# A change to a kernel

A Trainium2 kernel in raw Bass for eight cores. Each change is traced through the code before it is run; then its result is given, and at the end why.

## The inputs

From the reference program:

~~~python
kernel_name = 'mk_metaformer_d1_conv_nchw512_r2_3c65c9'
~~~

The reference program's inputs, by name, type and shape, before any split over the cores:

~~~text
x: float32 [8, 256, 32, 32]
L0_conv_wq: float32 [256, 256]
L0_conv_bq: float32 [256]
L0_conv_wk: float32 [256, 256]
L0_conv_bk: float32 [256]
L0_conv_wv: float32 [256, 256]
L0_conv_bv: float32 [256]
L0_conv_wo: float32 [256, 256]
L0_conv_bo: float32 [256]
L0_ffn_W_gate: float32 [256, 8]
L0_ffn_b_gate: float32 [8]
L0_ffn_W_thr: float32 [256, 1]
L0_ffn_b_thr: float32 [1]
L0_ffn_W_exp: float32 [8, 256, 256]
L0_ffn_b_exp: float32 [8, 256]
~~~

## The kernel

This version passes the check below. Parts that the changes do not touch are left out, as marked.

~~~python
from contextlib import ExitStack
import concourse.bass as bass
import concourse.mybir as mybir
from concourse.alu_op_type import AluOpType as ALU
F32 = mybir.dt.float32
F32R = mybir.dt.float32r
ACT = mybir.ActivationFunctionType
AX = mybir.AxisListType
CORES = 8
P = 128
C, SIDE = 256, 32
L = SIDE * SIDE
K2 = C // P
TILES = L // P
PAIRS = TILES // 2
HEADS, HD = 8, 32
E = 8
EPS_ATT = 1e-6
EPS_LN1 = 1e-6
EPS_LN2 = 1e-5
THRESHOLD = 0.25
NO_WEIGHT = 1e-30
GC = 10
WC = GC + E * C
CM = C + 2
STACK = 96
ROWS = E + 1
ACCS = 5
EXPERT_BANKS = 3
WARM_UP = 4
B_COLS = 3 * C + E + 1
B_ROW = 96
GATE_OPS = 8
GROUPS = [slice(0, GC + 2 * C)] + [slice(GC + 2 * g * C, GC + 2 * (g + 1) * C) for g in (1, 2, 3)]
PIECES = [(0, 0), (1, 0), (0, 1), (1, 1), (0, 2), (1, 2), (0, 3), (1, 3)]
DVE_PIECES = (0, 1, 2, 3, 4, 5)
def need(engine, semaphore, count):
    if count > 0:
        engine.wait_ge(semaphore, count)
def real(t):
    return 0 <= t < TILES
def pair(p):
    return slice(2 * p, 2 * p + 2)
def half(i):
    return slice(i * P, (i + 1) * P)
def build(nc, x_cm, x_tm, wk, wq, wv, wo, b_rows, b_value, w_gated, b_exp, out):
    ctx = ExitStack()
    with ctx:
        def sb(name, shape, dt=F32):
            return ctx.enter_context(nc.sbuf_tensor(name, shape, dt))
        def bank(name):
            return ctx.enter_context(nc.psum_tensor(name, [P, 512], F32))
        def sem(name):
            return ctx.enter_context(nc.semaphore(name))
        def f32(ap):
            return ap.bitcast(F32)
# ... lines 57 to 121 left out
        w_inv = sb("w_inv", [P, 2])
        w_scale = sb("w_scale", [P, 2, E])
        w_row = sb("w_row", [P, 4, ROWS])
        w_stack = sb("w_stack", [P, 2, STACK], F32R)
        w_turn = sb("w_turn", [STACK, 2, P], F32R)
        acc = sb("acc", [P, 2, C])
        acc_last = sb("acc_last", [P, 2, C])
        scaled = sb("scaled", [P, 2, 2, C])
        scaled7 = sb("scaled7", [P, 2, C])
# ... lines 131 to 139 left out
        turn_banks = banks[4:6]
        p_o, p_tq = banks[4], banks[5]
        p_xk, p_kv = banks[6], banks[7]
        p_tn, p_g = banks[6], banks[7]
        p_bkq, p_bog = banks[6], banks[7]
        p_ksum = banks[6][:, C:2 * C]
        p_sixth = banks[6][:, 0:C]
        mix_banks = (p_o, p_kv)
        G_EXP = GC + C + 2
        g_exp = p_g[:, G_EXP:G_EXP + E]
        g_sum = p_g[:, G_EXP + E:G_EXP + E + 1]
        chosen = p_g[:, G_EXP + 2 * E:G_EXP + 3 * E]
        w_sum = p_g[:, G_EXP + 3 * E:G_EXP + 3 * E + 1]
        def expert_bank(t, n):
            return expert_banks[(4 * t + n) % EXPERT_BANKS]
        def expert_columns(t, e):
            return expert_bank(t, (e - 1) // 2)[:, (e - 1) % 2 * C:((e - 1) % 2 + 1) * C]
        ld_w = [sem("ld_wk"), sem("ld_wq")]
        ld_wv, ld_wo, ld_b, ld_bv, ld_be = (sem(n) for n in ("ld_wv", "ld_wo", "ld_b", "ld_bv", "ld_be"))
        ld_e = [sem(f"ld_e{g}") for g in range(len(GROUPS))]
        cm_loaded = [sem(f"cm_loaded{p}") for p in range(PAIRS)]
        tm_loaded = [sem(f"tm_loaded{p}") for p in range(PAIRS)]
        y_stored = sem("y_stored")
        const_set, ones_set, pad_set = sem("const_set"), sem("ones_set"), sem("pad_set")
        w_mean_done, w_set_in = sem("w_mean_done"), sem("w_set_in")
        wo_mean, wo_set, bo_mean_set = sem("wo_mean"), sem("wo_set"), sem("bo_mean_set")
        bias_spread, bias_set = sem("bias_spread"), sem("bias_set")
        be_hi_set, be_set, we_hi_set = sem("be_hi_set"), sem("be_set"), sem("we_hi_set")
        we_lo_dve, we_lo_gp = sem("we_lo_dve"), sem("we_lo_gp")
        sums1_set, stats1_set, var1_set, rstd1_set = sem("sums1_set"), sem("stats1_set"), sem("var1_set"), sem("rstd1_set")
        shift1_set, mean1_set, n1_set, x_res_set = sem("shift1_set"), sem("mean1_set"), sem("n1_set"), sem("x_res_set")
        k_projected, k_t_set, k_exp_set, k_set = sem("k_projected"), sem("k_t_set"), sem("k_exp_set"), sem("k_set")
        keys_added, k_acc_step, k_fold_set = sem("keys_added"), sem("k_acc_step"), sem("k_fold_set")
        ksum_done, k_sum_set, xk_set, kv_done = sem("ksum_done"), sem("k_sum_set"), sem("xk_set"), sem("kv_done")
        kv_set, mix_done, mix_set = sem("kv_set"), sem("mix_done"), sem("mix_set")
        q_projected, q_t_set, q_exp_set, q_set = sem("q_projected"), sem("q_t_set"), sem("q_exp_set"), sem("q_set")
        q_dot_dve, q_dot_gp, den_set, den_e_set, z_set = (
            sem("q_dot_dve"), sem("q_dot_gp"), sem("den_set"), sem("den_e_set"), sem("z_set"))
        qz_dve, qz_gp, q_turned, q_turn_set = sem("qz_dve"), sem("qz_gp"), sem("q_turned"), sem("q_turn_set")
        attended, x2_set, power_set, rstd2_step = sem("attended"), sem("x2_set"), sem("power_set"), sem("rstd2_step")
        n_turned, n2_hi_set, n2_lo_set = sem("n_turned"), sem("n2_hi_set"), sem("n2_lo_set")
        gated, gate_step, thr_exp_set, g_exp_set = sem("gated"), sem("gate_step"), sem("thr_exp_set"), sem("g_exp_set")
        w_scale_set, w_set = sem("w_scale_set"), sem("w_set")
        experts_done, acc_step = sem("experts_done"), sem("acc_step")
        scaled_set, scaled7_set, b_term_set = sem("scaled_set"), sem("scaled7_set"), sem("b_term_set")
        pair_set, bias_sum_set, triple_set, y_set = sem("pair_set"), sem("bias_sum_set"), sem("triple_set"), sem("y_set")
        w_stack_step, w_turned, w_turn_set, be_done = (
            sem("w_stack_step"), sem("w_turned"), sem("w_turn_set"), sem("be_done"))
        last_step = sem("last_step")
        CONSTS = 8 + P // HD
        def flat(ap):
            return ap.rearrange("p k l -> p (k l)")
        def heads(ap):
            return ap.rearrange("p t (h d) -> p (t h) d", h=HEADS)
        block = ctx.enter_context(nc.Block())
        @block.sync
        def _(sp):
            def load_image(p):
                sp.dma_start(x_in[:, p].rearrange("p k l -> p (k l)"), x_cm[p]).then_inc(cm_loaded[p], 16)
            def load_tokens(p):
                sp.dma_start(x_tok[:, pair(p)].rearrange("p t c -> p (t c)"), x_tm[p]).then_inc(tm_loaded[p], 16)
            def load_experts(g):
                at = GROUPS[g]
                width = at.stop - at.start
                sp.dma_start(we_raw[:, :, at], w_gated[:, 2 * at.start:2 * at.stop].rearrange("p (k c) -> p k c", c=width)
                             ).then_inc(ld_e[g], 16)
            def load_projection(n, m):
                sp.dma_start(wkq_t[:, n], m).then_inc(ld_w[n], 16)
            load_projection(0, wk)
            load_image(0)
            load_tokens(0)
            load_image(1)
            load_tokens(1)
            load_image(2)
            load_tokens(2)
            load_image(3)
            load_projection(1, wq)
            load_tokens(3)
            load_experts(0)
            sp.dma_start(wo_raw[:, :, :], wo).then_inc(ld_wo, 16)
            load_experts(1)
            sp.dma_start(wv_t[:, :, :], wv).then_inc(ld_wv, 16)
            sp.dma_start(be_raw[:, :], b_exp).then_inc(ld_be, 16)
            load_experts(2)
            load_experts(3)
            for t in range(TILES - 1):
                sp.wait_ge(y_set, t + 1)
                sp.dma_start(out[t], y[:, t]).then_inc(y_stored, 16)
            sp.wait_ge(last_step, 10)
            sp.dma_start(out[TILES - 1], y[:, TILES - 1]).then_inc(y_stored, 16)
            sp.wait_ge(y_stored, 16 * TILES)
        @block.gpsimd
        def _(gp):
            gp.memset(b_pad[0:B_ROW, :], 0.0).then_inc(pad_set, 1)
            gp.memset(ident[:, :], 0.0).then_inc(const_set, 1)
            gp.wait_ge(const_set, 1)
            gp.affine_select(out=ident[:, :], in_=ident[:, :], compare_op=ALU.not_equal, fill=1.0, base=0,
                             pattern=[[-1, P]], channel_multiplier=1).then_inc(const_set, 1)
            gp.memset(neg_one[:, :], -1.0).then_inc(const_set, 1)
            gp.memset(neg_half[:, :], -0.5).then_inc(const_set, 1)
            gp.memset(zeros[:, :], 0.0).then_inc(const_set, 1)
            gp.memset(wo_c[:, :, C:CM], 0.0).then_inc(const_set, 1)
            gp.memset(f32(w_stack[:, :, :]), 0.0).then_inc(const_set, 1)
            gp.memset(mask[:, :, :], 0.0).then_inc(const_set, 1)
            gp.wait_ge(const_set, 8)
            for h in range(P // HD):
                at = slice(h * HD, (h + 1) * HD)
                gp.memset(mask[at, :, at], 1.0).then_inc(const_set, 1)
            gp.wait_ge(const_set, CONSTS)
            def scale_input(p):
                gp.wait_ge(stats1_set, 2 * p + 2)
                gp.tensor_scalar(var1[:, pair(p)], stats1[:, pair(p), 1], EPS_LN1, 1.0, ALU.add, ALU.mult).then_inc(var1_set, 1)
                gp.wait_ge(var1_set, p + 1)
                gp.tensor_tensor(rstd1[:, pair(p)], var1[:, pair(p)], neg_half[:, 0:2], ALU.pow).then_inc(rstd1_set, 1)
                gp.wait_ge(rstd1_set, p + 1)
                for t in (2 * p, 2 * p + 1):
                    gp.tensor_scalar(shift1[:, t:t + 1], stats1[:, t, 0:1], rstd1[:, t:t + 1], -1.0,
                                     ALU.mult, ALU.mult).then_inc(shift1_set, 1)
            def add_up_keys(p):
                gp.wait_ge(k_set, p + 1)
                if p > 1:
                    gp.wait_ge(k_acc_step, p - 1)
                gp.tensor_tensor(k_acc[:, :], k_o[:, pair(0)] if p == 1 else k_acc[:, :], k_o[:, pair(p)],
                                 ALU.add).then_inc(k_acc_step, 1)
            def fold_keys():
                gp.wait_ge(k_acc_step, PAIRS - 1)
                gp.tensor_tensor(k_fold[:, :], k_acc[:, 0], k_acc[:, 1], ALU.add).then_inc(k_fold_set, 1)
            def add_bias(p):
                if p == 0:
                    gp.wait_ge(bias_set, 2)
                gp.wait_ge(tm_loaded[p], 16)
                gp.tensor_tensor(x_res[:, pair(p)], x_tok[:, pair(p)], b_o.unsqueeze(1).to_broadcast([P, 2, C]),
                                 ALU.add).then_inc(x_res_set, 1)
            def experts_low(n):
                k, cols = PIECES[n][0], GROUPS[PIECES[n][1]]
                gp.wait_ge(we_hi_set, n + 1)
                gp.tensor_tensor(we_lo[:, k, cols], we_raw[:, k, cols], f32(we_hi[:, k, cols]),
                                 ALU.subtract).then_inc(we_lo_gp, 1)
            def dot_queries(p):
                gp.wait_ge(k_sum_set, 1)
                gp.wait_ge(q_set, p + 1)
                need(gp, den_set, p - 1)
                gp.tensor_tensor(q_dot[:, p % 2], q_o[:, pair(p)], k_sum[:, :].unsqueeze(1).to_broadcast([P, 2, C]),
                                 ALU.mult).then_inc(q_dot_gp, 1)
            def scale_queries(p):
                gp.wait_ge(z_set, p + 1)
                need(gp, q_turned, p - 1)
                gp.tensor_tensor(heads(qz[:, p % 2]), heads(q_o[:, pair(p)]),
                                 z[:, pair(p)].rearrange("p t h -> p (t h)").unsqueeze(2).to_broadcast([P, 2 * HEADS, HD]),
                                 ALU.mult).then_inc(qz_gp, 1)
            def scale_tokens(t):
                i = t % 4
                gp.wait_ge(power_set, t + 1)
                need(gp, w_scale_set, t - 3)
                gp.tensor_scalar(var2[:, i:i + 1], power[:, i:i + 1], 1.0 / C, EPS_LN2, ALU.mult, ALU.add).then_inc(rstd2_step, 1)
                gp.wait_ge(rstd2_step, 2 * t + 1)
                gp.tensor_tensor(rstd2[:, i:i + 1], var2[:, i:i + 1], neg_half[:, 0:1], ALU.pow).then_inc(rstd2_step, 1)
            def stack_weights(t):
                i, row = t % 2, w_row[:, t % 4]
                gp.wait_ge(w_set, t + 1)
                need(gp, w_turned, t - 1)
                gp.tensor_copy(w_stack[:, i, 0:ROWS], row).then_inc(w_stack_step, 1)
                gp.tensor_copy(w_stack[:, i, 64:64 + ROWS], row).then_inc(w_stack_step, 1)
                gp.wait_ge(w_stack_step, 3 * t + 1)
                gp.tensor_tensor(w_stack[:, i, 32:32 + ROWS], row, f32(w_stack[:, i, 0:ROWS]),
                                 ALU.subtract).then_inc(w_stack_step, 1)
            def add_pair(t):
                gp.wait_ge(scaled_set, 2 * t + 2)
                need(gp, bias_sum_set, t)
                gp.tensor_tensor(pair_sum[:, :], scaled[:, t % 2, 0], scaled[:, t % 2, 1], ALU.add).then_inc(pair_set, 1)
            def add_seventh(t):
                gp.wait_ge(scaled7_set, t + 1)
                gp.wait_ge(pair_set, t + 1)
                need(gp, triple_set, t)
                gp.tensor_tensor(bias_sum[:, :], pair_sum[:, :], scaled7[:, t % 2], ALU.add).then_inc(bias_sum_set, 1)
            def add_biases(t):
                gp.wait_ge(b_term_set, t + 1)
                gp.wait_ge(bias_sum_set, t + 1)
                need(gp, y_set, t)
                gp.tensor_tensor(triple[:, :], bias_sum[:, :], b_term[:, t % 2], ALU.add).then_inc(triple_set, 1)
            def finish(t):
                gp.wait_ge(acc_step, ACCS * (t + 1))
                gp.wait_ge(triple_set, t + 1)
                gp.tensor_tensor(y[:, t], acc[:, t % 2], triple[:, :], ALU.add).then_inc(y_set, 1)
            def step(s):
                if s > 0:
                    if real(s + 1):
                        scale_tokens(s + 1)
                    add_seventh(s - 1)
                stack_weights(s)
                if s == 1:
                    scale_queries(2)
                    dot_queries(3)
                if s == 3:
                    scale_queries(3)
                if s > 0:
                    add_biases(s - 1)
                    finish(s - 1)
                if s in (1, 3):
                    add_bias((s + 3) // 2)
                if s < TILES - 1:
                    add_pair(s)
# ... lines 342 to 362 left out
        def _(act):
            act.dma_start(b_pad[B_ROW:B_ROW + 1, :], b_rows).then_inc(ld_b, 16)
            act.dma_start(b_v[:, :], b_value).then_inc(ld_bv, 16)
            def projection_biases():
                act.wait_ge(bias_spread, 1)
                act.activation(b_kq1[:, :], p_bkq[:, :], ACT.Identity, bias=1.0).then_inc(bias_set, 1)
            def other_biases():
                act.wait_ge(bias_spread, 2)
                act.activation(b_og[:, :], p_bog[:, 0:C + E + 1], ACT.Copy).then_inc(bias_set, 1)
            def output_weights():
                act.wait_ge(ld_wo, 16)
                act.wait_ge(const_set, CONSTS)
                for k in range(K2):
                    act.activation(wo_c[:, k, 0:C], wo_raw[:, k], ACT.Copy, scale=-1.0 / C,
                                   accum_out=wo_c[:, k, C:C + 1]).then_inc(wo_mean, 1)
                for k in range(K2):
                    act.wait_ge(wo_mean, k + 1)
                    act.activation(wo_c[:, k, 0:C], wo_raw[:, k], ACT.Identity, bias=wo_c[:, k, C:C + 1]).then_inc(wo_set, 1)
            def output_bias():
                act.wait_ge(bias_set, 2)
                act.activation(bo_copy[:, :], b_o, ACT.Copy, scale=1.0 / C, accum_out=bo_mean[:, :]).then_inc(bo_mean_set, 1)
            def biases_high():
                act.wait_ge(ld_be, 16)
                act.activation(be_top[:, :], be_raw[:, :], ACT.Copy).then_inc(be_hi_set, 1)
                act.activation(be[0:64, :], be_raw[0:64, :], ACT.Copy).then_inc(be_hi_set, 1)
            def experts_high(n):
                k, g = PIECES[n]
                act.wait_ge(ld_e[g], 16)
                act.activation(we_hi[:, k, GROUPS[g]], we_raw[:, k, GROUPS[g]], ACT.Copy).then_inc(we_hi_set, 1)
            def normalise(p):
                act.wait_ge(shift1_set, 2 * p + 2)
                for t in (2 * p, 2 * p + 1):
                    act.activation(n1[:, t], x_tok[:, t], ACT.Identity, bias=shift1[:, t:t + 1],
                                   scale=rstd1[:, t:t + 1]).then_inc(n1_set, 1)
            def keys_exp(p):
                if p == 0:
                    act.wait_ge(const_set, CONSTS)
                act.wait_ge(k_t_set, 2 * p + 2)
                act.activation(flat(k_e[:, pair(p)]), k_banks[p][:, :], ACT.Exp, bias=neg_one[:, :]).then_inc(k_exp_set, 1)
            def queries_exp(p):
                act.wait_ge(q_t_set, 2 * p + 2)
                act.activation(flat(q_e[:, pair(p)]), q_banks[p][:, :], ACT.Exp,
                               bias=neg_one[:, :]).then_inc(q_exp_set, 1)
            def key_sums_out():
                act.wait_ge(ksum_done, 1)
                act.activation(k_sum[:, :], p_ksum, ACT.Copy).then_inc(k_sum_set, 1)
            def products_out():
                act.wait_ge(keys_added, PAIRS)
                act.activation(xk[:, :], p_xk[:, :], ACT.Copy).then_inc(xk_set, 1)
            def mix_out():
                for d in range(K2):
                    act.wait_ge(mix_done, d + 1)
                    act.activation(mix[:, d], mix_banks[d][:, 0:CM], ACT.Copy).then_inc(mix_set, 1)
            def queries_out(p):
                act.wait_ge(q_turned, p + 1)
                need(act, attended, 2 * (p - 1))
                act.activation(q_turn[:, p % 2].rearrange("p t k l -> p (t k l)"), p_tq[:, :], ACT.Copy).then_inc(q_turn_set, 1)
            def token_power(t):
                i = t % 4
                act.wait_ge(x2_set, 2 * t + 1)
                need(act, rstd2_step, 2 * (t - 4) + 1)
                act.activation(square[:, :], x2[:, i], ACT.Square, accum_out=power[:, i:i + 1]).then_inc(power_set, 1)
            def tokens_high(t):
                act.wait_ge(n_turned, t + 1)
                need(act, experts_done, 4 * (t - 1))
                act.activation(flat(n2_hi[:, t % 2]), p_tn[:, 0:C], ACT.Copy).then_inc(n2_hi_set, 1)
            def gate_exp(t):
                i = t % 2
                act.wait_ge(gate_step, GATE_OPS * t + 1)
                act.activation(thr_exp[:, i:i + 1], logit[:, i, E:E + 1], ACT.Exp, scale=-1.0).then_inc(thr_exp_set, 1)
                act.wait_ge(gate_step, GATE_OPS * t + 2)
                act.activation(g_exp, logit[:, i, 0:E], ACT.Exp, bias=neg_max[:, i:i + 1],
                               accum_out=g_sum).then_inc(g_exp_set, 1)
            def scale_pair(t):
                i = t % 2
                act.wait_ge(experts_done, 4 * t + 2)
                act.wait_ge(w_scale_set, t + 1)
                need(act, pair_set, t - 1)
                act.activation(scaled[:, i, 0], expert_columns(t, 3), ACT.Copy, scale=w_scale[:, i, 3:4]).then_inc(scaled_set, 1)
                act.activation(scaled[:, i, 1], expert_columns(t, 4), ACT.Copy, scale=w_scale[:, i, 4:5]).then_inc(scaled_set, 1)
            def scale_seventh(t):
                i = t % 2
                act.wait_ge(experts_done, 4 * t + 4)
                need(act, bias_sum_set, t - 1)
                act.activation(scaled7[:, i], expert_columns(t, 7), ACT.Copy, scale=w_scale[:, i, 7:8]).then_inc(scaled7_set, 1)
            def weights_out(t):
                act.wait_ge(w_turned, t + 1)
                need(act, be_done, t - 1)
                to_turn = p_tq if t == TILES - 1 else p_be
                act.activation(w_turn[:, t % 2], to_turn[0:STACK, 0:P], ACT.Copy).then_inc(w_turn_set, 1)
            def bias_out(t):
                act.wait_ge(be_done, t + 1)
                need(act, triple_set, t - 1)
                act.activation(b_term[:, t % 2], p_be[:, 0:C], ACT.Copy).then_inc(b_term_set, 1)
            def step(s):
                if s > 0:
                    weights_out(s - 1)
                    scale_seventh(s - 1)
                    gate_exp(s)
                if real(s + 1):
                    tokens_high(s + 1)
                if s % 2 == 0 and real(s + 2):
                    queries_out(s // 2 + 1)
                if s < TILES - 1:
                    scale_pair(s)
                if s > 0:
                    bias_out(s - 1)
                if real(s + 2):
                    token_power(s + 2)
                if s == TILES - 1:
                    weights_out(s)
            projection_biases()
            other_biases()
            keys_exp(0)
            normalise(0)
            normalise(1)
            keys_exp(1)
            normalise(2)
            keys_exp(2)
            experts_high(0)
            normalise(3)
            keys_exp(3)
            experts_high(1)
            experts_high(2)
            output_bias()
            experts_high(3)
            queries_exp(0)
            output_weights()
            products_out()
            key_sums_out()
            experts_high(4)
            experts_high(5)
            experts_high(6)
            queries_exp(1)
            queries_out(0)
            mix_out()
            experts_high(7)
            queries_exp(2)
            biases_high()
            token_power(0)
            tokens_high(0)
            token_power(1)
            gate_exp(0)
            queries_exp(3)
            for s in range(TILES):
                step(s)
        @block.vector
        def _(dve):
            def weights_in(n):
                dve.wait_ge(w_mean_done, n + 1)
                for k in range(K2):
                    dve.tensor_tensor(kq_w[n][:, k], turn_banks[n][:, 0:C], wkq_t[:, n, k], ALU.add).then_inc(w_set_in, 1)
            def biases_low():
                dve.wait_ge(be_hi_set, 1)
                dve.tensor_tensor(be[64:STACK, :], be_raw[64:STACK, :], f32(be_top[64:STACK, :]),
                                  ALU.subtract).then_inc(be_set, 1)
            def experts_low(n):
                k, cols = PIECES[n][0], GROUPS[PIECES[n][1]]
                dve.wait_ge(we_hi_set, n + 1)
                dve.tensor_tensor(we_lo[:, k, cols], we_raw[:, k, cols], f32(we_hi[:, k, cols]),
                                  ALU.subtract).then_inc(we_lo_dve, 1)
            def input_stats(p):
                dve.wait_ge(tm_loaded[p], 16)
                for t in (2 * p, 2 * p + 1):
                    dve.bn_stats(sums1[:, t], x_tok[:, t]).then_inc(sums1_set, 1)
                for t in (2 * p, 2 * p + 1):
                    dve.wait_ge(sums1_set, t + 1)
                    dve.bn_aggr(stats1[:, t], sums1[:, t]).then_inc(stats1_set, 1)
            def input_means():
                dve.wait_ge(bo_mean_set, 1)
                dve.wait_ge(stats1_set, TILES)
                dve.tensor_scalar(mean1[:, :], stats1[:, :, 0], bo_mean[:, :], None, ALU.add).then_inc(mean1_set, 1)
            def keys_out(p):
                if p == 0:
                    dve.wait_ge(bias_set, 1)
                dve.wait_ge(k_projected, 2 * p + 2)
                dve.wait_ge(rstd1_set, p + 1)
                for i in range(2):
                    t, at = 2 * p + i, slice(i * C, (i + 1) * C)
                    dve.scalar_tensor_tensor(k_banks[p][:, at], k_banks[p][:, at], rstd1[:, t:t + 1], b_kq1[:, 0:C],
                                             ALU.mult, ALU.add).then_inc(k_t_set, 1)
            def keys_map(p):
                dve.wait_ge(k_exp_set, p + 1)
                dve.scalar_tensor_tensor(flat(k_o[:, pair(p)]), flat(k_e[:, pair(p)]), 1.0, k_banks[p][:, :],
                                         ALU.min, ALU.max).then_inc(k_set, 1)
            def queries_in(p):
                dve.wait_ge(q_projected, 2 * p + 2)
                for i in range(2):
                    t, at = 2 * p + i, slice(i * C, (i + 1) * C)
                    dve.scalar_tensor_tensor(q_banks[p][:, at], q_banks[p][:, at], rstd1[:, t:t + 1],
                                             b_kq1[:, C:2 * C], ALU.mult, ALU.add).then_inc(q_t_set, 1)
            def queries_map(p):
                dve.wait_ge(q_exp_set, p + 1)
                dve.scalar_tensor_tensor(flat(q_o[:, pair(p)]), flat(q_e[:, pair(p)]), 1.0,
                                         q_banks[p][:, :],
                                         ALU.min, ALU.max).then_inc(q_set, 1)
            def dot_queries(p):
                dve.wait_ge(q_set, p + 1)
                dve.wait_ge(k_sum_set, 1)
                dve.tensor_tensor(q_dot[:, p % 2], q_o[:, pair(p)], p_ksum.unsqueeze(1).to_broadcast([P, 2, C]),
                                  ALU.mult).then_inc(q_dot_dve, 1)
            def denominator_sums(p):
                if p == 0:
                    dve.wait_ge(q_dot_dve, 1)
                else:
                    dve.wait_ge(q_dot_gp, p)
                dve.tensor_reduce(den[:, pair(p)].rearrange("p t h -> p (t h)"), heads(q_dot[:, p % 2]), AX.X,
                                  ALU.add).then_inc(den_set, 1)
            def invert_denominators(p):
                dve.wait_ge(den_set, p + 1)
                dve.tensor_scalar(den_e[:, pair(p)], den[:, pair(p)], EPS_ATT, None, ALU.add).then_inc(den_e_set, 1)
                dve.wait_ge(den_e_set, p + 1)
                dve.reciprocal(z[:, pair(p)], den_e[:, pair(p)]).then_inc(z_set, 1)
            def scale_queries(p):
                dve.wait_ge(z_set, p + 1)
                dve.tensor_tensor(heads(qz[:, p % 2]), heads(q_o[:, pair(p)]),
                                  z[:, pair(p)].rearrange("p t h -> p (t h)").unsqueeze(2).to_broadcast([P, 2 * HEADS, HD]),
                                  ALU.mult).then_inc(qz_dve, 1)
            def mask_kv():
                dve.wait_ge(kv_done, 1)
                dve.wait_ge(const_set, CONSTS)
                dve.tensor_tensor(flat(kv[:, :, :]), p_kv[:, 0:C], flat(mask[:, :, :]), ALU.mult).then_inc(kv_set, 1)
            def residual(t):
                dve.wait_ge(attended, t + 1)
                dve.wait_ge(x_res_set, t // 2 + 1)
                if t == 0:
                    dve.wait_ge(mean1_set, 1)
                need(dve, n_turned, t - 3)
                need(dve, w_stack_step, 3 * (t - 3))
                need(dve, power_set, t - 3)
                dve.scalar_tensor_tensor(x2[:, t % 4], p_o[:, 0:C], mean1[:, t:t + 1], x_res[:, t],
                                         ALU.subtract, ALU.add).then_inc(x2_set, 1)
                dve.tensor_tensor(w_row[:, t % 4, E:ROWS], mean1[:, t:t + 1], p_o[:, C:C + 1], ALU.subtract).then_inc(x2_set, 1)
            def tokens_low(t):
                dve.wait_ge(n2_hi_set, t + 1)
                dve.tensor_tensor(flat(n2_lo[:, t % 2]), p_tn[:, 0:C], f32(flat(n2_hi[:, t % 2])),
                                  ALU.subtract).then_inc(n2_lo_set, 1)
            def gate_logits(t):
                i = t % 2
                if t == 0:
                    dve.wait_ge(bias_set, 2)
                dve.wait_ge(gated, t + 1)
                dve.wait_ge(rstd2_step, 2 * t + 2)
                dve.scalar_tensor_tensor(logit[:, i], p_g[:, 0:E + 1], rstd2[:, t % 4:t % 4 + 1], b_g,
                                         ALU.mult, ALU.add).then_inc(gate_step, 1)
                dve.wait_ge(gate_step, GATE_OPS * t + 1)
                dve.tensor_reduce(neg_max[:, i:i + 1], logit[:, i, 0:E], AX.X, ALU.max, negate=True).then_inc(gate_step, 1)
            def gate_choice(t):
                i = t % 2
                at = slice(i, i + 1)
                dve.wait_ge(thr_exp_set, t + 1)
                dve.tensor_scalar(thr_den[:, at], thr_exp[:, at], 1.0, 1.0 / THRESHOLD, ALU.add, ALU.mult).then_inc(gate_step, 1)
                dve.wait_ge(gate_step, GATE_OPS * t + 3)
                dve.reciprocal(thr_inv[:, at], thr_den[:, at]).then_inc(gate_step, 1)
                dve.wait_ge(gate_step, GATE_OPS * t + 4)
                dve.wait_ge(g_exp_set, t + 1)
                dve.tensor_tensor(cut[:, at], g_sum, thr_inv[:, at], ALU.mult).then_inc(gate_step, 1)
                dve.wait_ge(gate_step, GATE_OPS * t + 5)
                dve.scalar_tensor_tensor(chosen, g_exp, cut[:, at], zeros[:, :], ALU.subtract, ALU.max,
                                         accum_out=w_sum).then_inc(gate_step, 1)
                dve.wait_ge(gate_step, GATE_OPS * t + 6)
                dve.tensor_scalar(w_top[:, at], w_sum, NO_WEIGHT, None, ALU.max).then_inc(gate_step, 1)
                dve.wait_ge(gate_step, GATE_OPS * t + 7)
                dve.reciprocal(w_inv[:, at], w_top[:, at]).then_inc(gate_step, 1)
                dve.wait_ge(gate_step, GATE_OPS * t + 8)
                need(dve, scaled7_set, t - 1)
                dve.tensor_scalar(w_scale[:, i], chosen, w_inv[:, at], rstd2[:, t % 4:t % 4 + 1],
                                  ALU.mult, ALU.mult).then_inc(w_scale_set, 1)
                dve.tensor_scalar(w_row[:, t % 4, 0:E], chosen, w_inv[:, at], None, ALU.mult).then_inc(w_set, 1)
            def add(t, e, base=None):
                i = t % 2
                psum = p_g[:, GC:GC + C]
                if e:
                    psum = expert_columns(t, e)
                    dve.wait_ge(acc_step, ACCS * t + (e if e < 3 else e - 2))
                    dve.wait_ge(experts_done, 4 * t + (e - 1) // 2 + 1)
                else:
                    dve.wait_ge(w_scale_set, t + 1)
                    need(dve, y_set, t - 1)
                dve.scalar_tensor_tensor(acc[:, i], psum, w_scale[:, i, e:e + 1], acc[:, i] if base is None else base,
                                         ALU.mult, ALU.add).then_inc(acc_step, 1)
            def step(s):
                gate_choice(s)
                add(s, 0, x2[:, s % 4])
                if s > 0:
                    add(s, 1)
                if real(s + 1):
                    tokens_low(s + 1)
                if s == 0:
                    add(s, 1)
                add(s, 2)
                if s == 0:
                    queries_map(3)
                add(s, 5)
                if s == 0:
                    add(s, 6)
                    denominator_sums(2)
                    invert_denominators(2)
                if s == 2:
                    denominator_sums(3)
                    invert_denominators(3)
                if real(s + 2):
                    residual(s + 2)
                if real(s + 1):
                    gate_logits(s + 1)
                if s == 0:
                    biases_low()
                if s > 0:
                    add(s, 6)
            def last_step_of_all():
                t, i = TILES - 1, (TILES - 1) % 2
                even, odd, odd_sum = acc_last[:, 0], acc_last[:, 1], p_g[:, GC:GC + C]
                gate_choice(t)
                def add_last(e, chain, base, source, ready):
                    if e > 1:
                        dve.wait_ge(last_step, e - 1)
                    dve.wait_ge(experts_done, 4 * t + ready)
                    dve.scalar_tensor_tensor(chain, source, w_scale[:, i, e:e + 1], base, ALU.mult, ALU.add).then_inc(last_step, 1)
                dve.wait_ge(w_scale_set, t + 1)
                dve.scalar_tensor_tensor(even, p_g[:, GC:GC + C], w_scale[:, i, 0:1], x2[:, t % 4], ALU.mult, ALU.add).then_inc(last_step, 1)
                dve.wait_ge(experts_done, 4 * t + 1)
                dve.tensor_scalar(odd, expert_columns(t, 1), w_scale[:, i, 1:2], None, ALU.mult).then_inc(last_step, 1)
                add_last(2, even, even, expert_columns(t, 2), 1)
                add_last(3, odd, odd, expert_columns(t, 3), 2)
                add_last(4, even, even, expert_columns(t, 4), 2)
                add_last(5, odd_sum, odd, expert_columns(t, 5), 3)
                dve.wait_ge(last_step, 5)
                dve.wait_ge(experts_done, 4 * t + 4)
                dve.scalar_tensor_tensor(even, p_sixth, w_scale[:, i, 6:7], even, ALU.mult, ALU.add).then_inc(last_step, 1)
                dve.wait_ge(last_step, 7)
                dve.tensor_tensor(even, odd_sum, even, ALU.add).then_inc(last_step, 1)
                dve.wait_ge(last_step, 8)
                dve.wait_ge(be_done, TILES)
                dve.tensor_tensor(even, p_o[:, 0:C], even, ALU.add).then_inc(last_step, 1)
                dve.wait_ge(last_step, 9)
                dve.wait_ge(experts_done, 4 * t + 5)
                dve.scalar_tensor_tensor(y[:, t], expert_columns(t, 7), w_scale[:, i, 7:8], even,
                                         ALU.mult, ALU.add).then_inc(last_step, 1)
            dve.memset(cen_n[:, :], -1.0 / C).then_inc(ones_set, 1)
            dve.memset(ones[:, :], 1.0).then_inc(ones_set, 1)
            weights_in(0)
            input_stats(0)
            keys_out(0)
            input_stats(1)
            keys_map(0)
            input_stats(2)
            keys_out(1)
            keys_out(2)
            input_stats(3)
            keys_map(1)
            weights_in(1)
            keys_map(2)
            keys_out(3)
            keys_map(3)
            queries_in(0)
            experts_low(0)
            queries_map(0)
            experts_low(1)
            experts_low(2)
            experts_low(3)
            input_means()
            dot_queries(0)
            denominator_sums(0)
            invert_denominators(0)
            scale_queries(0)
            mask_kv()
            queries_in(1)
            queries_map(1)
            queries_in(2)
            residual(0)
            queries_map(2)
            experts_low(4)
            tokens_low(0)
            denominator_sums(1)
            invert_denominators(1)
            experts_low(5)
            queries_in(3)
            residual(1)
            gate_logits(0)
            for s in range(TILES - 1):
                step(s)
            last_step_of_all()
        @block.tensor
        def _(pe):
            def product(to, terms, first=True, last=True):
                for n, (a, b) in enumerate(terms):
                    m = pe.matmul(to, a, b, start=first and n == 0, stop=last and n == len(terms) - 1)
                return m
            def parts(a, b):
                return [(a[k], b[k]) for k in range(K2)]
            def chunks(buf, at):
                return [buf[:, k, at] for k in range(K2)]
            def warm_up(n):
                for _ in range(n):
                    pe.matmul(p_kv[:, 0:P], cen_n[:, :], cen_n[:, :], start=True, stop=True)
            def spread_biases(to, at):
                pe.wait_ge(ones_set, 2)
                pe.wait_ge(pad_set, 1)
                pe.wait_ge(ld_b, 16)
                pe.matmul(to[:, 0:at.stop - at.start], ones[0:B_ROW + 1, :], b_pad[:, at], start=True, stop=True).then_inc(bias_spread, 1)
            def weight_means(n):
                pe.wait_ge(ld_w[n], 16)
                product(turn_banks[n][:, 0:C], [(cen_n[:, :], wkq_t[:, n, k]) for k in range(K2)]).then_inc(w_mean_done, 1)
            def project(t, n, to, signal):
                p, i = t // 2, t % 2
                product(to[:, i * C:(i + 1) * C], [(x_in[:, p, k, half(i)], kq_w[n][:, k]) for k in range(K2)]).then_inc(signal, 1)
            def project_keys(p):
                pe.wait_ge(cm_loaded[p], 16)
                if p == 0:
                    for k in range(K2):
                        pe.wait_ge(w_set_in, k + 1)
                        first = pe.matmul(k_banks[0][:, 0:C], x_in[:, 0, k, half(0)], kq_w[0][:, k], start=k == 0, stop=k == K2 - 1)
                    first.then_inc(k_projected, 1)
                for t in range(2 * p if p else 1, 2 * p + 2):
                    project(t, 0, k_banks[p], k_projected)
            def project_queries(p, tiles=2, at=0):
                if p == 0:
                    pe.wait_ge(w_set_in, 2 * K2)
                pe.wait_ge(k_set, p + 1)
                for t in range(2 * p + at, 2 * p + at + tiles):
                    project(t, 1, q_banks[p], q_projected)
            def add_keys(p):
                pe.wait_ge(n1_set, 2 * p + 2)
                pe.wait_ge(k_set, p + 1)
                for t in (2 * p, 2 * p + 1):
                    for c in range(K2):
                        last = pe.matmul(p_xk[:, c * C:(c + 1) * C], n1[:, t, half(c)], k_o[:, t],
                                         start=t == 0 and c == 0, stop=t == TILES - 1, skip_group_check=True)
                last.then_inc(keys_added, 1)
            def sum_keys():
                pe.wait_ge(k_fold_set, 1)
                pe.wait_ge(ones_set, 2)
                pe.wait_ge(xk_set, 1)
                pe.matmul(p_ksum, ones[:, :], k_fold[:, :], start=True, stop=True).then_inc(ksum_done, 1)
            def form_kv():
                pe.wait_ge(xk_set, 1)
                pe.wait_ge(ld_wv, 16)
                for v in range(K2):
                    for c in range(K2):
                        pe.matmul(p_kv[:, half(v)], wv_t[:, c, half(v)], xk[:, c * C + v * P:c * C + (v + 1) * P],
                                  start=v == 0 and c == 0, stop=False, skip_group_check=True)
            def value_bias():
                pe.wait_ge(k_sum_set, 1)
                pe.wait_ge(ld_bv, 16)
                for v in range(K2):
                    last = pe.matmul(p_kv[:, half(v)], b_v[:, half(v)], k_sum[0:1, half(v)], start=False, stop=True,
                                     skip_group_check=True)
                last.then_inc(kv_done, 1)
            def form_mix():
                pe.wait_ge(kv_set, 1)
                pe.wait_ge(wo_set, K2)
                for d, to in enumerate(mix_banks):
                    pe.matmul(to[:, 0:CM], kv[:, d], wo_c[:, d], start=True, stop=True).then_inc(mix_done, 1)
            def turn_queries(p):
                if p == 0:
                    pe.wait_ge(qz_dve, 1)
                    pe.wait_ge(w_set_in, 2 * K2)
                    pe.wait_ge(const_set, 2)
                else:
                    pe.wait_ge(qz_gp, p)
                need(pe, q_turn_set, p)
                for i in range(2):
                    for k in range(K2):
                        last = pe.transpose(p_tq[:, (i * K2 + k) * P:(i * K2 + k + 1) * P], qz[:, p % 2, i, half(k)], ident[:, :])
                last.then_inc(q_turned, 1)
            def attend(t):
                p, i = t // 2, t % 2
                pe.wait_ge(q_turn_set, p + 1)
                if t == 0:
                    pe.wait_ge(mix_set, K2)
                need(pe, x2_set, 2 * t)
                product(p_o[:, 0:CM], [(q_turn[:, p % 2, i, k], mix[:, k]) for k in range(K2)]).then_inc(attended, 1)
            def turn_tokens(t):
                pe.wait_ge(x2_set, 2 * t + 1)
                if t == 0:
                    pe.wait_ge(mix_set, 1)
                need(pe, n2_lo_set, t)
                for k in range(K2):
                    last = pe.transpose(p_tn[:, half(k)], x2[:, t % 4, half(k)], ident[:, :])
                last.then_inc(n_turned, 1)
            def weight_columns(t, to, at, width):
                i, cols, all_tokens = t % 2, slice(at, at + width), slice(0, P)
                high, low = chunks(n2_hi[:, i], all_tokens), chunks(n2_lo[:, i], all_tokens)
                w_hi, w_lo = chunks(we_hi, cols), chunks(we_lo, cols)
                product(to, parts(high, w_hi) + parts(high, w_lo), last=False)
                pe.wait_ge(n2_lo_set, t + 1)
                return product(to, parts(low, w_hi), first=False)
            def split_ready(g):
                done = range(1 + max(n for n in range(len(PIECES)) if PIECES[n][1] == g))
                pe.wait_ge(we_lo_dve, len([n for n in done if n in DVE_PIECES]))
                need(pe, we_lo_gp, len([n for n in done if n not in DVE_PIECES]))
            def gate(t):
                if t == 0:
                    split_ready(0)
                    pe.wait_ge(mix_set, K2)
                pe.wait_ge(n2_hi_set, t + 1)
                need(pe, acc_step, ACCS * (t - 1) + 1)
                need(pe, w_set, t)
                weight_columns(t, p_g[:, 0:GC + C], 0, GC + C).then_inc(gated, 1)
            def bank_free(t, n):
                use = 4 * t + n - EXPERT_BANKS
                if use < 0:
                    pe.wait_ge(q_set, n + 1)
                elif use % 4 == 0 and use // 4 == TILES - 1:
                    pe.wait_ge(last_step, 3)
                elif use % 4 == 1:
                    pe.wait_ge(scaled_set, 2 * (use // 4) + 2)
                elif use % 4 == 3:
                    pe.wait_ge(scaled7_set, use // 4 + 1)
                elif use % 4 == 0:
                    pe.wait_ge(acc_step, ACCS * (use // 4) + 3)
                else:
                    pe.wait_ge(acc_step, ACCS * (use // 4) + 5)
            def experts(t, n):
                if t == 0:
                    split_ready(min(n + 1, 3))
                bank_free(t, n)
                width = 2 * C if n < 3 else C
                weight_columns(t, expert_bank(t, n)[:, 0:width], GC + (2 * n + 1) * C, width).then_inc(experts_done, 1)
            def turn_weights_out(t):
                pe.wait_ge(w_stack_step, 3 * t + 3)
                if t == 0:
                    pe.wait_ge(q_set, PAIRS)
                if t < TILES - 1:
                    need(pe, b_term_set, t)
                    pe.transpose(p_be[0:STACK, 0:P], f32(w_stack[:, t % 2]), ident[:, :]).then_inc(w_turned, 1)
                else:
                    pe.wait_ge(q_turn_set, PAIRS)
                    pe.transpose(p_tq[0:STACK, 0:P], f32(w_stack[:, t % 2]), ident[:, :]).then_inc(w_turned, 1)
            def expert_biases(t):
                if t == 0:
                    pe.wait_ge(be_hi_set, 2)
                    pe.wait_ge(be_set, 1)
                pe.wait_ge(w_turn_set, t + 1)
                if t == TILES - 1:
                    pe.wait_ge(x2_set, 2 * TILES)
                pe.matmul((p_o if t == TILES - 1 else p_be)[:, 0:C], w_turn[:, t % 2], be[:, :], start=True, stop=True).then_inc(be_done, 1)
            def step(s):
                experts(s, 0)
                experts(s, 1)
                if real(s + 1):
                    turn_tokens(s + 1)
                if s % 2 == 0 and real(s + 2):
                    turn_queries(s // 2 + 1)
                if s > 0:
                    expert_biases(s - 1)
                experts(s, 2)
                if real(s + 2):
                    attend(s + 2)
                if real(s + 1):
                    gate(s + 1)
                experts(s, 3)
                turn_weights_out(s)
            def last_step_of_all():
                s = TILES - 1
                experts(s, 0)
                experts(s, 1)
                expert_biases(s - 1)
                bank_free(s, 2)
                weight_columns(s, expert_columns(s, 5), GC + 5 * C, C).then_inc(experts_done, 1)
                turn_weights_out(s)
                weight_columns(s, p_sixth, GC + 6 * C, C).then_inc(experts_done, 1)
                expert_biases(s)
                experts(s, 3)
# ... lines 927 to 958 left out
def kernel(**inputs):
# ... lines 960 to 963 left out
    def given(name):
        return _np.asarray(inputs[name])
    def fold(a):
        return _np.ascontiguousarray(a.reshape(K2, P, a.shape[-1]).transpose(1, 0, 2))
# ... lines 968 to 993 left out
    args = [nc.dram_tensor(f"in_{name}", a.shape, _mybir.dt.from_np(a.dtype), kind="ExternalInput").ap()
            for name, a in first.items()]
    args.append(nc.dram_tensor("out_x", (TILES, P, C), _mybir.dt.float32, kind="ExternalOutput").ap())
# ... lines 997 to 1003 left out
~~~

## The check

Each version is built for the chip and then run in the instruction-level simulator with its race detector on. The run must end, and the outputs must be finite and agree with the reference within bounds. A version can fail by a data race, a semaphore race, a deadlock, NaN or inf, wrong values, a read of memory that it has not written, or a refusal by the build. The simulator fills memory that was never written with NaN and refuses most reads of bytes that still belong to an earlier tile. The race detector takes semaphore waits and drains, with what follows from them, as order. Queue order serves between TensorE's matmuls and transposes, except in the row-tile case below; on another engine it does not order a compute instruction's write after an earlier compute instruction's read, whatever the distance. It also counts as data races, when nothing orders them, two engines on one PSUM bank and 32-partition quadrant, reads included; two matmuls from different row tiles of one tiling mode into one bank and quadrant; and two Pool instructions in which different Q7 cores both read or both write the same 16 partitions, the cores being counted from each operand's start partition. A wait on an engine's compute instruction covers its earlier compute instructions. Most reads of SBUF or PSUM bytes last written under another tensor's name are refused, padding included.

## Change 1, to the kernel above

~~~diff
--- before.py
+++ after.py
@@ -185,7 +185,7 @@
         pair_set, bias_sum_set, triple_set, y_set = sem("pair_set"), sem("bias_sum_set"), sem("triple_set"), sem("y_set")
         w_stack_step, w_turned, w_turn_set, be_done = (
             sem("w_stack_step"), sem("w_turned"), sem("w_turn_set"), sem("be_done"))
-        last_step = sem("last_step")
+        last_step, odd_set = sem("last_step"), sem("odd_set")
         CONSTS = 8 + P // HD
         def flat(ap):
             return ap.rearrange("p k l -> p (k l)")
@@ -225,7 +225,7 @@
             for t in range(TILES - 1):
                 sp.wait_ge(y_set, t + 1)
                 sp.dma_start(out[t], y[:, t]).then_inc(y_stored, 16)
-            sp.wait_ge(last_step, 10)
+            sp.wait_ge(last_step, 9)
             sp.dma_start(out[TILES - 1], y[:, TILES - 1]).then_inc(y_stored, 16)
             sp.wait_ge(y_stored, 16 * TILES)
         @block.gpsimd
@@ -445,6 +445,11 @@
                 act.wait_ge(experts_done, 4 * t + 4)
                 need(act, bias_sum_set, t - 1)
                 act.activation(scaled7[:, i], expert_columns(t, 7), ACT.Copy, scale=w_scale[:, i, 7:8]).then_inc(scaled7_set, 1)
+            def start_odd_chain():
+                t = TILES - 1
+                act.wait_ge(w_scale_set, t + 1)
+                act.wait_ge(experts_done, 4 * t + 1)
+                act.activation(acc_last[:, 1], expert_columns(t, 1), ACT.Copy, scale=w_scale[:, t % 2, 1:2]).then_inc(odd_set, 1)
             def weights_out(t):
                 act.wait_ge(w_turned, t + 1)
                 need(act, be_done, t - 1)
@@ -455,9 +460,12 @@
                 need(act, triple_set, t - 1)
                 act.activation(b_term[:, t % 2], p_be[:, 0:C], ACT.Copy).then_inc(b_term_set, 1)
             def step(s):
+                if s == TILES - 1:
+                    gate_exp(s)
                 if s > 0:
                     weights_out(s - 1)
                     scale_seventh(s - 1)
+                if 0 < s < TILES - 1:
                     gate_exp(s)
                 if real(s + 1):
                     tokens_high(s + 1)
@@ -465,6 +473,8 @@
                     queries_out(s // 2 + 1)
                 if s < TILES - 1:
                     scale_pair(s)
+                else:
+                    start_odd_chain()
                 if s > 0:
                     bias_out(s - 1)
                 if real(s + 2):
@@ -673,28 +683,24 @@
                 t, i = TILES - 1, (TILES - 1) % 2
                 even, odd, odd_sum = acc_last[:, 0], acc_last[:, 1], p_g[:, GC:GC + C]
                 gate_choice(t)
-                def add_last(e, chain, base, source, ready):
-                    if e > 1:
-                        dve.wait_ge(last_step, e - 1)
+                def add_last(e, chain, base, source, ready, own=0):
+                    need(dve, last_step, own)
                     dve.wait_ge(experts_done, 4 * t + ready)
                     dve.scalar_tensor_tensor(chain, source, w_scale[:, i, e:e + 1], base, ALU.mult, ALU.add).then_inc(last_step, 1)
                 dve.wait_ge(w_scale_set, t + 1)
                 dve.scalar_tensor_tensor(even, p_g[:, GC:GC + C], w_scale[:, i, 0:1], x2[:, t % 4], ALU.mult, ALU.add).then_inc(last_step, 1)
-                dve.wait_ge(experts_done, 4 * t + 1)
-                dve.tensor_scalar(odd, expert_columns(t, 1), w_scale[:, i, 1:2], None, ALU.mult).then_inc(last_step, 1)
-                add_last(2, even, even, expert_columns(t, 2), 1)
+                dve.wait_ge(odd_set, 1)
+                add_last(2, even, even, expert_columns(t, 2), 1, 1)
                 add_last(3, odd, odd, expert_columns(t, 3), 2)
-                add_last(4, even, even, expert_columns(t, 4), 2)
-                add_last(5, odd_sum, odd, expert_columns(t, 5), 3)
-                dve.wait_ge(last_step, 5)
-                dve.wait_ge(experts_done, 4 * t + 4)
-                dve.scalar_tensor_tensor(even, p_sixth, w_scale[:, i, 6:7], even, ALU.mult, ALU.add).then_inc(last_step, 1)
+                add_last(4, even, even, expert_columns(t, 4), 2, 2)
+                add_last(5, odd_sum, odd, expert_columns(t, 5), 3, 3)
+                add_last(6, even, even, p_sixth, 4, 4)
+                dve.wait_ge(last_step, 6)
+                dve.tensor_tensor(even, odd_sum, even, ALU.add).then_inc(last_step, 1)
                 dve.wait_ge(last_step, 7)
-                dve.tensor_tensor(even, odd_sum, even, ALU.add).then_inc(last_step, 1)
-                dve.wait_ge(last_step, 8)
                 dve.wait_ge(be_done, TILES)
                 dve.tensor_tensor(even, p_o[:, 0:C], even, ALU.add).then_inc(last_step, 1)
-                dve.wait_ge(last_step, 9)
+                dve.wait_ge(last_step, 8)
                 dve.wait_ge(experts_done, 4 * t + 5)
                 dve.scalar_tensor_tensor(y[:, t], expert_columns(t, 7), w_scale[:, i, 7:8], even,
                                          ALU.mult, ALU.add).then_inc(last_step, 1)
@@ -864,7 +870,8 @@
                 if use < 0:
                     pe.wait_ge(q_set, n + 1)
                 elif use % 4 == 0 and use // 4 == TILES - 1:
-                    pe.wait_ge(last_step, 3)
+                    pe.wait_ge(odd_set, 1)
+                    pe.wait_ge(last_step, 2)
                 elif use % 4 == 1:
                     pe.wait_ge(scaled_set, 2 * (use // 4) + 2)
                 elif use % 4 == 3:
~~~

### Trace

1. Hunks in order.
 - Semaphores: `odd_set` is added.
 - SP: the final wait on `last_step` goes from 10 to 9.
 - ACT: new `start_odd_chain` reads expert column 1 of tile 7 and `w_scale[:, 1, 1:2]`, writes `acc_last[:, 1]`, and increments `odd_set`.
 - ACT `step`: `gate_exp(7)` moves ahead of `weights_out(6)` and `scale_seventh(6)`; `start_odd_chain()` runs at s = 7 after `scale_seventh(6)`.
 - DVE: the `tensor_scalar` that started `odd` is gone; `add_last` takes `own`; the tail is renumbered.
 - PE: `bank_free` for use 28 waits `odd_set` 1 and `last_step` 2 instead of `last_step` 3.

2. Banks at t = 7. `(4*t+n) % 3` gives n = 0: 28 → slot 1 (experts 1, 2); n = 1: 29 → slot 2 (3, 4); n = 2: 30 → slot 0 (5); n = 3: 31 → slot 1 (7). Expert 6 is in `p_sixth`, bank 6. At t = 6 the slots are 0, 1, 2, 0. The definition of `expert_banks` is left out; these indices within the list are what the argument uses, along with its being apart from the named banks.

3. New `last_step` numbers: expert 0 → 1, expert 2 → 2, expert 3 → 3, expert 4 → 4, expert 5 → 5, expert 6 → 6, sum → 7, `p_o` bias → 8, `y` → 9. All increments come from DVE, so no second engine can satisfy a wait. SP's `wait_ge(last_step, 9)` matches the instruction that writes `y[:, 7]`.

4. Does each DVE chain link wait for its base? Same-engine read-after-write on DVE needs a wait or an explicit drain; the Trainium skill's VectorE page says that the DRAIN after each op does not make it safe.
 - Expert 2: own = 1, covers `even` from expert 0.
 - Expert 3: own = 0, so `need` emits nothing. Its base `odd` comes from ACT, and `dve.wait_ge(odd_set, 1)` stands earlier on the DVE queue.
 - Expert 4: own = 2, `even` from expert 2.
 - Expert 5: own = 3, `odd` from expert 3.
 - Expert 6: own = 4, `even` from expert 4.
 - Sum: waits 6, covering `odd_sum` (5) and `even` (6).
 - Bias waits 7; `y` waits 8.
 Every link has its wait.

5. Write after read on DVE: expert 5 overwrites `p_g[:, GC:GC + C]`, which expert 0 read. Its wait on `last_step` 3 covers instruction 1. Expert 3 overwrites `odd` in place and nobody else has read it. Closed.

6. Who writes `acc_last[:, 1]` before its first read? `act.activation(acc_last[:, 1], expert_columns(t, 1), ACT.Copy, scale=w_scale[:, t % 2, 1:2])` fills all 256 columns on 128 partitions under the same name. DVE reads it after `odd_set`. The operand form (PSUM input, SBUF output, per-partition scale) equals that of `scale_pair`. Arithmetic is the same product as the removed `tensor_scalar`.

7. Are the inputs of the ACT instruction ready? `w_scale_set` 8 comes from `gate_choice(7)`, which writes all of `w_scale[:, 1]`; `experts_done` 4*7+1 = 29 is `experts(7, 0)`, which fills slot 1. Nothing rewrites `w_scale[:, 1]` afterwards.

8. PSUM conflict on slot 1: could ACT reading expert 1 overlap DVE reading expert 2 in the same bank? This would be a collision, reads included. `dve.wait_ge(odd_set, 1)` precedes `add_last(2, ...)`, so it cannot. Expert 0 before that wait reads `p_g`, bank 7. PE then writes slot 2, slot 0, bank 6, bank 5 and bank 4 before returning to slot 1.

9. PE reuse of slot 1: `experts(7, 3)` has use = 31 − 3 = 28, so 28 % 4 == 0 and 28 // 4 == 7. It waits `odd_set` 1 (ACT's read of expert 1) and `last_step` 2 (DVE's read of expert 2). Both readers are covered. The final DVE read of expert 7 waits `experts_done` 33: 29, 30, 31 for expert 5, 32 for expert 6, 33 for expert 7. The increments agree with `ready` 3, 4 and 5.

10. The moved `gate_exp(7)`: does it touch bank 7 beside another engine? It writes `g_exp` and `g_sum` after `gate_step` 8*7+2 = 58, so the DVE read of `p_g[:, 0:E + 1]` (57) is complete, and it followed `gated` 8 from PE. DVE's next work is `add(6, 6)`, slot 2. `gate_choice(7)` touches `g_sum` only after `g_exp_set` 8. PE issues no later `gate`. The older readers of `thr_exp[:, 1]` and `g_exp` are earlier DVE instructions, covered by 57 and 58.

11. The move also removes an implied cover: `g_exp_set` 8 used to include `scale_seventh(6)` and `weights_out(6)`. Does DVE need that? `gate_choice(7)` overwrites `w_scale[:, 1]`, last read on ACT by tile 5, and `need(dve, scaled7_set, t - 1)` asks for 6, which is tile 5. Tile 6 uses `w_scale[:, 0]`. `scale_seventh(6)` reads slot 0; DVE reads slot 0 only after `experts_done` 31, whose PE instruction followed `bank_free(7, 2)`: use 27 waits `scaled7_set` 7. `w_row[:, 3]` was protected by `residual(7)` waiting `w_stack_step` 12. No cover is missing.

12. Deadlock from the earlier `gate_exp(7)`? It needs `gate_logits(7)` in DVE step 6, which needs PE `gate(7)` and `rstd2_step` 16.
 - PE before `gate(7)`: `expert_biases(5)` needs `w_turn_set` 6 (ACT step 6), and `experts(6, 2)` needs `scaled7_set` 6 (also ACT step 6). `gate(7)` needs `n2_hi_set` 8 (ACT step 6), `acc_step` 31 and `w_set` 7 (DVE step 6).
 - Pool's `scale_tokens(7)` opens its step 6 and needs `power_set` 8, from `token_power(7)` in ACT step 5.
 - DVE up to `gate_logits(7)` needs `experts_done` 27 and `n2_hi_set` 8.
 None needs `weights_out(6)` or `scale_seventh(6)`. Middle steps 1 to 6 keep the old ACT order through `if 0 < s < TILES - 1`; `gate_exp(0)` stays before the loop; step 7 runs it exactly once.

13. Deadlock from `start_odd_chain` ahead of `bias_out(6)` and `weights_out(7)`? It needs `experts_done` 29: `experts(7, 0)` has use 25 and waits `scaled_set` 14, set in ACT step 6. It needs `w_scale_set` 8: `gate_choice(7)` waits, apart from DVE's own `gate_step` counts, only on `gate_exp(7)`, already issued, and `scaled7_set` 6. Its ACT predecessors need `w_turned` 7 and `experts_done` 28, both from PE step 6. `experts(7, 1)` needs `acc_step` 35 from `add(6, 6)`. After that, `expert_biases(6)` feeds `bias_out(6)`; Pool's `stack_weights(7)` follows `add_seventh(6)`, fed by `scaled7_set` 7; `weights_out(7)` then frees `expert_biases(7)`; and PE reaches `experts(7, 3)`, whose `last_step` 2 does not depend on it. No cycle appears.

14. The left-out Pool call list and PE tail are not shown; no changed printed line needs another user of `last_step`. The riskiest new access is ACT's read of slot 1 beside DVE's expert 2 read and PE's rewrite with expert 7. It is closed by `dve.wait_ge(odd_set, 1)` and by the pair of waits in `bank_free`. No fault was found, so the forecast is a pass.

Verdict before the run: it passes the check (chance of passing: 93 in 100).

### Result

The version passed the check.

## Why change 1 passed

A near version failed with a data race:

~~~text
PsumBankConflict: PSUM bank conflict (core 0): DVE READ(bank1) and the earlier Activation READ(bank1) both use PSUM bank 1, partitions 0-31, and nothing orders them: the earlier instruction is Activation instruction #110 and engine DVE is only synchronized with Activation instructions through #109.
Prior Instruction I-601 : ACT Activation wait:S[experts_done]>=29 out=[dt.float32@acc_last_set+256:[[512, 128], [1, 256]]] in=[dt.float32@bank1_set:[[512, 128], [1, 256]], 0, dt.float32@w_scale_set+9:[[16, 128], [1, 1]], 0] func=ActivationFunctionType.Copy  update:S[odd_set]++1
[cut]
~~~

From that version to this one:

~~~diff
--- before.py
+++ after.py
@@ -461,7 +461,10 @@
                 act.activation(b_term[:, t % 2], p_be[:, 0:C], ACT.Copy).then_inc(b_term_set, 1)
             def step(s):
+                if s == TILES - 1:
+                    gate_exp(s)
                 if s > 0:
                     weights_out(s - 1)
                     scale_seventh(s - 1)
+                if 0 < s < TILES - 1:
                     gate_exp(s)
                 if real(s + 1):
@@ -687,6 +690,6 @@
                 dve.wait_ge(w_scale_set, t + 1)
                 dve.scalar_tensor_tensor(even, p_g[:, GC:GC + C], w_scale[:, i, 0:1], x2[:, t % 4], ALU.mult, ALU.add).then_inc(last_step, 1)
+                dve.wait_ge(odd_set, 1)
                 add_last(2, even, even, expert_columns(t, 2), 1, 1)
-                dve.wait_ge(odd_set, 1)
                 add_last(3, odd, odd, expert_columns(t, 3), 2)
                 add_last(4, even, even, expert_columns(t, 4), 2, 2)
~~~

The rule comes from the check's text: two engines on one PSUM bank and quadrant, reads included, must be ordered. The Trainium skill's PSUM page also counts ACT against VectorE reads as a collision on the chip.

The easiest place to break is bank1. `expert_columns(t, 1)` and `expert_columns(t, 2)` are its two halves; ACT now reads the first in `start_odd_chain`, DVE the second in `add_last(2, ...)`. Without `odd_set`, both need only `experts_done` 29 and `w_scale_set` 8, and the DVE read also its own `last_step` 1. In this version `dve.wait_ge(odd_set, 1)` stands before `add_last(2, even, even, expert_columns(t, 2), 1, 1)`, so ACT's read has ended.

The near version has that wait one line later. Its message names DVE READ(bank1) against ACT I-601, which waits `experts_done` 29 and raises `odd_set`. DVE knew ACT only through #109, which fits `gate_exp(7)`'s second activation, directly before the chain start in that order. The printed part of the message gives the DVE instruction no id, but after ACT's read only `add_last(2, ...)` reads bank1 on DVE before the moved wait.

In the kernel before the change DVE read both halves itself. The moved `gate_exp` does not order the pair. PE's rewrite with expert 7 is held by `odd_set` 1 and `last_step` 2.

The trace in hindsight. The forecast was right, and step 8 decided it by naming the bank collision and the `odd_set` wait that closes it.

Step 8 also holds one false detail: "slot 2, slot 0, bank 6, bank 5 and bank 4". `turn_weights_out(s)` writes `p_tq` before `p_sixth` is written, and `expert_biases(6)` writes `p_be` in between, so the order is slot 2, `p_be`, slot 0, bank 5, bank 6, bank 4. The conclusion stands, since the return to slot 1 is gated by `bank_free`.

Steps 2 and 14 lean on left-out lines: the definition of `expert_banks`, the Pool call list and the PE tail. The message confirms bank1 for slot 1, and the pass settles the deadlock doubts of steps 12 and 13 in the simulator.

To carry over. When one of two operations on the halves of a PSUM bank moves to another engine, check that the two accesses are ordered, for example by the later one waiting for the earlier one's completion, even when both only read disjoint columns.
